# A change to a kernel

A Trainium2 kernel in Tile for eight cores. Each change is traced through the code before it is run; then its result is given, and at the end why.

## The reference

~~~python
import numpy as np
import jax
import jax.numpy as jnp
def _softmax(x, axis=-1):
    return jax.nn.softmax(x, axis=axis)
def _gelu(x):
    return jax.nn.gelu(x, approximate=True)
def _silu(x):
    return jax.nn.silu(x)
def _sigmoid(x):
    return jax.nn.sigmoid(x)
def _layernorm(x, axis=-1, eps=1e-05):
    m = jnp.mean(x, axis=axis, keepdims=True)
    v = jnp.var(x, axis=axis, keepdims=True)
    return (x - m) / jnp.sqrt(v + eps)
def _scatter_add(tgt, idx, src, axis=0):
    return tgt.at[idx].add(src)
def _segment_sum(src, seg, n):
    return jax.ops.segment_sum(src, seg, n)
kernel_name = 'mk_sandwich_d1_jaxref_r4_e679bc'
def setup_float32(seed: int=0):
    np.random.seed(seed)
    _w = jnp.asarray
    def _L0_attn_setup():
        import jax, jax.numpy as jnp
        import numpy as np
        HIDDEN = 512
        N_HEADS = 16
        HEAD_DIM = HIDDEN // N_HEADS
        BATCH = 2
        SEQ = 512
        key = jax.random.key(0)
        ks = jax.random.split(key, 9)
        std = HIDDEN ** (-0.5)
        inp = {'hidden_states': jax.random.normal(ks[0], (BATCH, SEQ, HIDDEN), dtype=jnp.float32), 'q_w': jax.random.normal(ks[1], (HIDDEN, HIDDEN), dtype=jnp.float32) * std, 'k_w': jax.random.normal(ks[2], (HIDDEN, HIDDEN), dtype=jnp.float32) * std, 'v_w': jax.random.normal(ks[3], (HIDDEN, HIDDEN), dtype=jnp.float32) * std, 'o_w': jax.random.normal(ks[4], (HIDDEN, HIDDEN), dtype=jnp.float32) * std, 'q_b': jnp.zeros((HIDDEN,), dtype=jnp.float32), 'k_b': jnp.zeros((HIDDEN,), dtype=jnp.float32), 'v_b': jnp.zeros((HIDDEN,), dtype=jnp.float32), 'o_b': jnp.zeros((HIDDEN,), dtype=jnp.float32)}
        return inp
    _L0_attn_in = _L0_attn_setup()
    def _L0_ffn_setup():
        import jax, jax.numpy as jnp
        import numpy as np
        HIDDEN = 512
        INTER = 2048
        BATCH, LOCAL_SEQ = (2, 1024)
        key = jax.random.key(0)
        k1, k2, k3 = jax.random.split(key, 3)
        h_shard = jax.random.normal(k1, (BATCH, LOCAL_SEQ, HIDDEN), dtype=jnp.float32)
        w_gate_up = jax.random.normal(k2, (2 * INTER, HIDDEN), dtype=jnp.float32) * 0.02
        w_down = jax.random.normal(k3, (HIDDEN, INTER), dtype=jnp.float32) * 0.02
        return {'h_shard': h_shard, 'w_gate_up': w_gate_up, 'w_down': w_down}
    _L0_ffn_in = _L0_ffn_setup()
    _d = {'L0_attn_hidden_states': _L0_attn_in['hidden_states'], 'L0_attn_q_w': _L0_attn_in['q_w'], 'L0_attn_k_w': _L0_attn_in['k_w'], 'L0_attn_v_w': _L0_attn_in['v_w'], 'L0_attn_o_w': _L0_attn_in['o_w'], 'L0_attn_q_b': _L0_attn_in['q_b'], 'L0_attn_k_b': _L0_attn_in['k_b'], 'L0_attn_v_b': _L0_attn_in['v_b'], 'L0_attn_o_b': _L0_attn_in['o_b'], 'L0_ffn_w_gate_up': _L0_ffn_in['w_gate_up'], 'L0_ffn_w_down': _L0_ffn_in['w_down']}
    _x0 = _d['L0_attn_hidden_states']
    _d['L0_attn_hidden_states'] = jax.random.normal(jax.random.fold_in(jax.random.key(0), 1), (2, 1024, 512), dtype=_x0.dtype)
    del _x0
    return _d
def reference_float32(L0_attn_hidden_states, L0_attn_q_w, L0_attn_k_w, L0_attn_v_w, L0_attn_o_w, L0_attn_q_b, L0_attn_k_b, L0_attn_v_b, L0_attn_o_b, L0_ffn_w_gate_up, L0_ffn_w_down):
    def _L0_attn_ref(hidden_states, q_w, k_w, v_w, o_w, q_b, k_b, v_b, o_b):
        import jax, jax.numpy as jnp
        import numpy as np
        HIDDEN = 512
        N_HEADS = 16
        HEAD_DIM = HIDDEN // N_HEADS
        BATCH = 2
        SEQ = 512
        b, s, _ = hidden_states.shape
        def proj(w, bias):
            y = hidden_states @ w.T + bias
            return y.reshape(b, s, N_HEADS, HEAD_DIM).transpose(0, 2, 1, 3)
        q = proj(q_w, q_b)
        k = proj(k_w, k_b)
        v = proj(v_w, v_b)
        scale = 1.0 / jnp.sqrt(jnp.float32(HEAD_DIM))
        scores = jnp.einsum('bhqd,bhkd->bhqk', q, k) * scale
        qi = jnp.arange(s)[:, None]
        ki = jnp.arange(s)[None, :]
        scores = jnp.where(ki > qi, -jnp.inf, scores)
        attn = jax.nn.softmax(scores.astype(jnp.float32), axis=-1).astype(q.dtype)
        out = jnp.einsum('bhqk,bhkd->bhqd', attn, v)
        out = out.transpose(0, 2, 1, 3).reshape(b, s, HIDDEN)
        return out @ o_w.T + o_b
    def _L0_ffn_ref(h_shard, w_gate_up, w_down):
        import jax, jax.numpy as jnp
        import numpy as np
        HIDDEN = 512
        INTER = 2048
        BATCH, LOCAL_SEQ = (2, 1024)
        batch, local_seq, hidden = h_shard.shape
        gate_up = jnp.einsum('bsh,oh->bso', h_shard, w_gate_up)
        gate, up = jnp.split(gate_up, 2, axis=-1)
        h = jax.nn.silu(gate) * up
        out = jnp.einsum('bsi,hi->bsh', h, w_down)
        return out
    x = L0_attn_hidden_states
    x = x + _layernorm(_L0_attn_ref(_layernorm(x, axis=-1), L0_attn_q_w, L0_attn_k_w, L0_attn_v_w, L0_attn_o_w, L0_attn_q_b, L0_attn_k_b, L0_attn_v_b, L0_attn_o_b), axis=-1)
    x = x + _layernorm(_L0_ffn_ref(_layernorm(x, axis=-1), L0_ffn_w_gate_up, L0_ffn_w_down), axis=-1)
    return x
_drawn_inputs = setup_float32
def setup_float32(seed=0):
    import zlib
    import numpy as np
    out = dict(_drawn_inputs(seed))
    spreads = {'L0_attn_q_b': (0.0, 0.1),
     'L0_attn_k_b': (0.0, 0.1),
     'L0_attn_v_b': (0.0, 0.1),
     'L0_attn_o_b': (0.0, 0.1)}
    factors = {}
    for name, (base, spread) in spreads.items():
        noise = np.random.default_rng([zlib.crc32(name.encode()), seed]).standard_normal(out[name].shape)
        drawn = base * np.exp(spread * noise) if base else spread * noise
        out[name] = jnp.asarray(drawn.astype(out[name].dtype))
    for name, factor in factors.items():
        out[name] = (out[name] * factor).astype(out[name].dtype)
    return out
def setup_inputs():
    return {k: jnp.asarray(v).astype(jnp.bfloat16) for k, v in setup_float32(0).items()}
def reference(**inputs):
    out = reference_float32(**{k: v.astype(jnp.float32) for k, v in inputs.items()})
    return jax.tree.map(lambda v: v.astype(jnp.bfloat16), out)
~~~

## The kernel

This version passes the check below.

~~~python
from concourse import mybir, bass
from concourse.libnrt import PhysicalAddress, get_dma_mask_from_physical, logical_to_physical_core_id
ET = mybir.EngineType
ALU = mybir.AluOpType
AF = mybir.ActivationFunctionType
BF = mybir.dt.bfloat16
F32 = mybir.dt.float32
EPS = 1e-5
SCALE = 1.0 / (32.0 ** 0.5)
GROUPS = [list(range(8))]
def input_shard_spec():
    r8 = ("core_a", "core_b", "hbm")
    j4 = ("core_b", "hbm")
    return {
        "L0_attn_hidden_states": ("core_a", None, None),
        "L0_attn_q_w": (j4, None),
        "L0_attn_k_w": (j4, None),
        "L0_attn_v_w": (j4, None),
        "L0_attn_q_b": (j4,),
        "L0_attn_k_b": (j4,),
        "L0_attn_v_b": (j4,),
        "L0_attn_o_w": (r8, None),
        "L0_ffn_w_gate_up": (r8, None),
        "L0_ffn_w_down": (None, r8),
    }
def peer_of(arm, rank):
    base = arm.logical - arm.logical % 8
    ph = logical_to_physical_core_id(base + rank, node_id_4=arm.node_id_4, trn_type="TRN2")
    return ph, PhysicalAddress.from_phys(ph)
def kernel(tc, ins, outs):
    nc = tc.nc
    x_in = ins["L0_attn_hidden_states"]
    out = outs[0]
    with (
        tc.sbuf_pool(name="const", bufs=1) as cp,
        tc.sbuf_pool(name="work", bufs=2) as wp,
        tc.sbuf_pool(name="pp", bufs=12) as ppool,
        tc.psum_pool(name="big", bufs=2) as big,
        tc.psum_pool(name="acc", bufs=1) as accp,
        tc.manual_schedule(),
    ):
        xt = cp.tile([128, 8, 512], BF, name="xt")
        xown = cp.tile([128, 2, 512], BF, name="xown")
        xs = cp.tile([128, 2, 512], BF, name="xs")
        wq_raw = cp.tile([128, 3, 512], BF, name="wq_raw")
        o_raw = cp.tile([64, 512], BF, name="o_raw")
        gu_raw = cp.tile([128, 4, 512], BF, name="gu_raw")
        d_raw = cp.tile([128, 4, 256], BF, name="d_raw")
        qb = cp.tile([128, 1], BF, name="qb")
        kb = cp.tile([128, 1], BF, name="kb")
        qb32 = cp.tile([128, 1], F32, name="qb32")
        kb32 = cp.tile([128, 1], F32, name="kb32")
        vb = cp.tile([128, 128], BF, name="vb")
        ob = cp.tile([1, 512], BF, name="ob")
        ident = cp.tile([128, 128], BF, name="ident")
        trim = cp.tile([128, 128], BF, name="trim")
        ones = cp.tile([128, 128], BF, name="ones")
        onesj = cp.tile([128, 4, 32], BF, name="onesj")
        sel = cp.tile([128, 4, 4, 32], BF, name="sel")
        eps = cp.tile([128, 1], F32, name="eps")
        mhalf = cp.tile([128, 4], F32, name="mhalf")
        wqkvT = cp.tile([128, 3, 4, 128], BF, name="wqkvT")
        wa_snd = cp.tile([128, 256 + 1024], BF, name="wa_snd")
        wa = cp.tile([128, 8, 256 + 1024], BF, name="wa")
        wb_snd = cp.tile([128, 1024], BF, name="wb_snd")
        wbf = cp.tile([128, 8, 1024], BF, name="wbf")
        d_snd = cp.tile([128, 1024], BF, name="d_snd")
        wdf = cp.tile([128, 8, 1024], BF, name="wdf")
        o_snd = wa_snd[:, :256].rearrange("p (h c) -> p h c", h=4)
        wo = wa[:, :, :256].rearrange("p r (h c) -> p r h c", h=4)
        wgu = [w.rearrange("p r (q h c) -> p q r h c", q=2, h=4) for w in (wa[:, :, 256:], wbf[:])]
        wd = wdf[:].rearrange("p r (b h) -> p r b h", b=2)
        xnT = [cp.tile([128, 4, 4, 128], BF, name=f"xnT{t}") for t in range(2)]
        qT = [cp.tile([128, 512], BF, name=f"qT{t}") for t in range(2)]
        kT = [cp.tile([128, 512], BF, name=f"kT{t}") for t in range(2)]
        vv = [cp.tile([128, 4, 128], BF, name=f"vv{t}") for t in range(2)]
        at_snd = [cp.tile([128, 4, 128], BF, name=f"at_snd{t}") for t in range(2)]
        at_rcv = [cp.tile([128, 4, 128], BF, name=f"at_rcv{t}") for t in range(2)]
        fin = [[cp.tile([128, 256], BF, name=f"fin{t}{c}") for c in range(2)] for t in range(2)]
        fall = [[[cp.tile([128, 4, 256], BF, name=f"fall{t}{c}{b}") for b in range(2)] for c in range(2)] for t in range(2)]
        xv = x_in[0].rearrange("(n p) f -> p n f", p=128)
        guv = ins["L0_ffn_w_gate_up"].rearrange("(a p) h -> p a h", p=128)
        for n in range(4):
            nc.sync.dma_start(out=xt[:, n], in_=xv[:, n])
        for n in (0, 1):
            nc.sync.dma_start(out=wq_raw[:, n, :], in_=ins[f"L0_attn_{'qkv'[n]}_w"][:, :])
        nc.sync.dma_start(out=gu_raw[:, 0:2], in_=guv[:, 0:2])
        nc.sync.dma_start(out=o_raw[:], in_=ins["L0_attn_o_w"][:, :])
        for n in (4, 6):
            nc.sync.dma_start(out=xt[:, n : n + 2], in_=xv[:, n : n + 2])
        nc.sync.dma_start(out=wq_raw[:, 2, :], in_=ins["L0_attn_v_w"][:, :])
        nc.sync.dma_start(out=qb[:], in_=ins["L0_attn_q_b"].rearrange("(p o) -> p o", o=1))
        nc.sync.dma_start(out=kb[:], in_=ins["L0_attn_k_b"].rearrange("(p o) -> p o", o=1))
        nc.sync.dma_start(out=vb[:], in_=ins["L0_attn_v_b"].rearrange("(o f) -> o f", o=1).to_broadcast([128, 128]))
        nc.sync.dma_start(out=gu_raw[:, 2:4], in_=guv[:, 2:4])
        nc.sync.dma_start(out=d_raw[:], in_=ins["L0_ffn_w_down"].rearrange("(a p) i -> p a i", p=128))
        nc.sync.dma_start(out=ob[:], in_=ins["L0_attn_o_b"].rearrange("(o f) -> o f", o=1))
        pid = nc.sync.partition_id()
        xo = x_in[0].rearrange("(t k p) f -> k p t f", t=2, k=4, p=128)
        nc.sync.dma_start(out=xown[:], in_=xo[bass.ds(pid % 4, 1)].rearrange("k p t f -> p (k t) f"))
        nc.vector.memset(ones[:], 1.0)
        nc.vector.memset(mhalf[:], -0.5)
        nc.vector.memset(eps[:], EPS)
        nc.scalar.preload_act_table_set("exp_and_others")
        nc.gpsimd.memset(ident[:], 0.0)
        nc.gpsimd.affine_select(out=ident[:], in_=ident[:], compare_op=ALU.not_equal, fill=1.0, base=0, pattern=[[-1, 128]], channel_multiplier=1)
        nc.gpsimd.memset(trim[:], 1.0)
        nc.gpsimd.affine_select(out=trim[:], in_=trim[:], compare_op=ALU.is_ge, fill=0.0, base=0, pattern=[[1, 128]], channel_multiplier=-1)
        nc.gpsimd.memset(sel[:], 0.0)
        nc.gpsimd.affine_select(out=sel[:], in_=sel[:], compare_op=ALU.not_equal, fill=1.0, base=0, pattern=[[-1, 4], [-32, 4], [0, 32]], channel_multiplier=1)
        nc.gpsimd.memset(onesj[:], 0.0)
        for j in range(4):
            nc.gpsimd.memset(onesj[:].rearrange("p j (a b) -> p j a b", b=4)[:, j, :, j], 1.0)
        def warm_up(tile, n):
            for _ in range(n):
                nc.tensor.matmul(tile, ones[:], ones[:].unsqueeze(1).to_broadcast([128, 4, 128]), start=True, stop=True)
        def stats(src, tag):
            st = wp.tile([128, 6], F32, name=f"st_{tag}")
            mv = wp.tile([128, 2], F32, name=f"mv_{tag}")
            rs = wp.tile([128, 1], F32, name=f"rs_{tag}")
            ve = wp.tile([128, 1], F32, name=f"ve_{tag}")
            nc.vector.bn_stats(st[:], src)
            nc.vector.bn_aggr(mv[:], st[:])
            nc.vector.tensor_scalar(ve[:], mv[:, 1:2], EPS, None, ALU.add)
            nc.gpsimd.tensor_tensor(rs[:], ve[:], mhalf[:, 0:1], ALU.pow)
            return mv, rs
        def transposes(srcs, width, tag="big"):
            pt = (big if tag == "big" else accp).tile([128, 8, 128], BF, name="pt", tag=tag)
            for i, s in enumerate(srcs):
                nc.tensor.transpose(pt[:, i, :width], s, ident[: s.shape[0], : s.shape[0]])
            return pt[:, : len(srcs), :width]
        def exchange_attention(cc, t, sem):
            for arm in tc.SwitchCoreId([ET.Pool], n=128):
                r = arm.logical % 8
                tr = []
                for k in range(4):
                    _, pa = peer_of(arm, r // 4 * 4 + k)
                    tr.append(bass.RemoteDMATransfer(
                        dma_engine_mask=0xF << (4 * k), srcs=[at_snd[t][:, k]],
                        dsts=[bass.Dst(at_rcv[t][:, r % 4], rid=pa.rid, pnc=pa.pnc, write_sem=sem.sem)]))
                cc.remote_dma_fused(tr)
            cc.wait_inc(sem, 16, acquire=[at_rcv[t][:]])
        def to_rank0(cc, t, sems):
            for arm in tc.SwitchCoreId([ET.Pool], n=128):
                r = arm.logical % 8
                ph, pa = peer_of(arm, 0)
                mask = get_dma_mask_from_physical(int(arm) % 128, ph)
                for c in range(2):
                    sem = sems[(2 * (r // 4) + c) % len(sems)].sem
                    cc.remote_dma_fused([bass.RemoteDMATransfer(
                        dma_engine_mask=mask, srcs=[fin[t][c][:]],
                        dsts=[bass.Dst(fall[t][c][r // 4][:, r % 4], rid=pa.rid, pnc=pa.pnc, write_sem=sem)])])
                if r == 0:
                    n = [sum(get_dma_mask_from_physical(peer_of(arm, 4 * b + k)[0], ph).bit_count() for k in range(4)) for b in range(2)]
                    if len(sems) == 1:
                        cc.wait_inc(sems[0], 2 * sum(n), acquire=[f[:] for fc in fall[t] for f in fc])
                    else:
                        for c in range(2):
                            for b in range(2):
                                cc.wait_inc(sems[2 * b + c], n[b], acquire=[fall[t][c][b][:]])
        st0 = cp.tile([128, 8, 6], F32, name="st0")
        mv0 = cp.tile([128, 8, 2], F32, name="mv0")
        ve0 = cp.tile([128, 8], F32, name="ve0")
        rs0 = cp.tile([128, 8], F32, name="rs0")
        junk = cp.tile([128, 512], BF, name="junk")
        ex2 = cp.tile([128, 8], F32, name="ex2")
        msq = cp.tile([128, 8], F32, name="msq")
        xns = cp.tile([128, 8, 512], BF, name="xns")
        with tc.collective(replica_groups=GROUPS, shared_outs=[t[:] for t in (wa, wbf, wdf, *at_rcv, *fall[0][0], *fall[0][1])], sems=6) as cc:
            s_wa, s_at0, s_wb, s_wd, s_at1, s_out = cc.sems
            wt = big.tile([128, 512], F32, name="wt", tag="big")
            warm_up(wt[:], 9)
            def ln0_sums(n):
                nc.scalar.activation(junk[:], xt[:, n, :], AF.Identity, scale=1.0 / 512, accum_out=mv0[:, n, 0:1])
                nc.scalar.activation(junk[:], xt[:, n, :], AF.Square, scale=512.0 ** -0.5, accum_out=ex2[:, n : n + 1])
            def ln0_small(n):
                nc.vector.tensor_tensor(msq[:, n : n + 1], mv0[:, n, 0:1], mv0[:, n, 0:1], ALU.mult)
                nc.vector.scalar_tensor_tensor(ve0[:, n : n + 1], ex2[:, n : n + 1], EPS, msq[:, n : n + 1], ALU.add, ALU.subtract)
            def ln0_stats(n):
                nc.vector.bn_stats(st0[:, n, :], xt[:, n, :])
            def ln0_aggr(n):
                nc.vector.bn_aggr(mv0[:, n, :], st0[:, n, :])
            def ln0_eps(a, b):
                nc.vector.tensor_scalar(ve0[:, a:b], mv0[:, a:b, 1], EPS, None, ALU.add)
            def ln0_pow(a, b):
                nc.gpsimd.tensor_tensor(rs0[:, a:b], ve0[:, a:b], mhalf[:, : b - a], ALU.pow)
            def ln0_apply(n):
                nc.vector.tensor_scalar(xns[:, n, :], xt[:, n, :], mv0[:, n, 0:1], rs0[:, n : n + 1], ALU.subtract, ALU.mult)
            def ln0_turn(n, tag, copy):
                pt = transposes([xns[:, n + j, 128 * i : 128 * i + 128] for j in range(2) for i in range(4)], 128, tag)
                copy(xnT[n // 4][:, n % 4 : n % 4 + 2].rearrange("p j h f -> p (j h) f"), pt)
            def attn_weight(i, tag, copy):
                copy(wqkvT[:, i], transposes([wq_raw[:, i, 128 * h : 128 * h + 128] for h in range(4)], 128, tag))
            def gate_up_weight(g, tag):
                pt = transposes([gu_raw[:, 2 * g + q, 128 * h : 128 * h + 128] for q in range(2) for h in range(4)], 128, tag)
                return lambda copy: copy((wb_snd[:] if g else wa_snd[:, 256:]).rearrange("p (q c) -> p q c", c=128), pt)
            def down_weight(tag):
                pt = transposes([d_raw[:, a, 128 * b : 128 * b + 128] for b in range(2) for a in range(4)], 128, tag)
                nc.vector.tensor_copy(d_snd[:].rearrange("p (a f) -> p a f", f=128), pt)
            pqs = {}
            def proj(i, t, tag, engine, hs=range(4)):
                if 0 in hs:
                    pqs[i, t] = accp.tile([128, 512], F32, name=f"pq{i}", tag=tag)
                pq = pqs[i, t]
                for h in hs:
                    nc.tensor.matmul(pq[:], wqkvT[:, i, h, :], xnT[t][:, :, h, :], start=h == 0, stop=h == 3)
                if 3 in hs:
                    proj_out(i, t, engine)
            def late_queries(j0, j1, tag):
                pk = accp.tile([128, 512], F32, name="pk", tag=tag)
                c = slice(128 * j0, 128 * j1)
                for h in range(4):
                    nc.tensor.matmul(pk[:, c], wqkvT[:, 0, h, :], xnT[1][:, j0:j1, h, :], start=h == 0, stop=h == 3)
                nc.vector.tensor_scalar(qT[1][:, c], pk[:, c], qb32[:], None, ALU.add)
            def first_keys(j0, j1, tag):
                pk = accp.tile([128, 512], F32, name="pk", tag=tag)
                c = slice(128 * j0, 128 * j1)
                for h in range(4):
                    nc.tensor.matmul(pk[:, c], wqkvT[:, 1, h, :], xnT[0][:, j0:j1, h, :], start=h == 0, stop=h == 3)
                nc.vector.tensor_scalar(kT[0][:, c], pk[:, c], kb32[:], None, ALU.add)
            def proj_out(i, t, engine):
                if engine is None:
                    return
                pq = pqs[i, t]
                dst, bias = ((qT, qb32), (kT, kb32))[i]
                if engine is nc.scalar:
                    nc.scalar.activation(dst[t][:], pq[:], AF.Identity, bias=bias[:])
                else:
                    nc.vector.tensor_scalar(dst[t][:], pq[:], bias[:], None, ALU.add)
            pvs = {}
            def val(t, js):
                if 0 in js:
                    pvs[t] = accp.tile([128, 4, 128], F32, name="pv", tag=("po1", "ps0")[t])
                for j in js:
                    for h in range(4):
                        nc.tensor.matmul(pvs[t][:, j, :], xnT[t][:, j, h, :], wqkvT[:, 2, h, :], start=h == 0, stop=h == 3)
            def val_out(t):
                nc.vector.tensor_tensor(vv[t][:], pvs[t][:], vb[:].unsqueeze(1).to_broadcast([128, 4, 128]), ALU.add)
            steps = [(0, kts) for kts in ([0], [1], [2, 3])] + [(1, kts) for kts in ([0], [1], [2], [3], [4], [5], [6, 7])]
            accs = {}
            probs = {}
            def spans(step):
                t, kts = steps[step]
                at = 0
                for kt in kts:
                    j0 = max(0, kt - 4 * t)
                    w = 512 - 128 * j0
                    yield kt, j0, at, w
                    at += w
            def score(step, pr):
                t, kts = steps[step]
                sc = big.tile([128, 2, 512], F32, name="sc", tag="big")
                for kt, j0, at, w in spans(step):
                    for hh in range(2):
                        h = 2 * pr + hh
                        nc.tensor.matmul(sc[:, hh, at : at + w], kT[kt // 4][32 * h : 32 * h + 32, 128 * (kt % 4) : 128 * (kt % 4) + 128],
                                         qT[t][32 * h : 32 * h + 32, 128 * j0 :], start=True, stop=True)
                pt = ppool.tile([128, 2, 512], BF, name="P")
                nc.scalar.activation(pt[:, :, : at + w], sc[:, :, : at + w], AF.Exp, scale=SCALE)
                probs[step, pr] = pt
            def masks(step):
                t, kts = steps[step]
                for pr in range(2):
                    for kt, j0, at, w in spans(step):
                        if kt >= 4 * t:
                            p = probs[step, pr][:, :, at : at + 128]
                            if t:
                                nc.vector.tensor_tensor(p, p, trim[:].unsqueeze(1).to_broadcast([128, 2, 128]), ALU.mult)
                            else:
                                nc.gpsimd.affine_select(out=p, in_=p, compare_op=ALU.is_ge, fill=0.0, base=0, pattern=[[0, 2], [1, 128]], channel_multiplier=-1)
            def values(step):
                t, kts = steps[step]
                if kts[0] == 0:
                    accs[t] = (accp.tile([128, 512], F32, name="po", tag=f"po{t}"), accp.tile([128, 128], F32, name="ps", tag=f"ps{t}"))
                po, ps = accs[t]
                for kt, j0, at, w in spans(step):
                    for h in range(4):
                        nc.tensor.matmul(po[32 * h : 32 * h + 32, 128 * j0 :], vv[kt // 4][:, kt % 4, 32 * h : 32 * h + 32], probs[step, h // 2][:, h % 2, at : at + w],
                                         start=kt == 0, stop=kt == 4 * t + 3)
            def row_sums(step):
                t, kts = steps[step]
                po, ps = accs[t]
                for kt, j0, at, w in spans(step):
                    for j in range(j0, 4):
                        for h in range(4):
                            nc.tensor.matmul(ps[32 * h : 32 * h + 32, :], onesj[:, j, :], probs[step, h // 2][:, h % 2, at + 128 * (j - j0) : at + 128 * (j - j0) + 128],
                                             start=kt == 0 and j == 0, stop=kt == 4 * t + 3 and j == 3)
            def attend(step, *between):
                for pr in range(2):
                    score(step, pr)
                    for call in between[pr] if pr < len(between) else ():
                        call()
                if step < 3:
                    masks(step)
            def do(f, *args):
                return lambda: f(*args)
            recs = {}
            def invert(t):
                po, ps = accs[t]
                rec = wp.tile([128, 128], BF, name="rec")
                pc = wp.tile([128, 512], F32, name="pc")
                nc.scalar.copy(pc[:], po[:])
                with nc.allow_low_precision("probabilities are bf16"):
                    nc.vector.reciprocal(rec[:], ps[:])
                recs[t] = rec, pc
                check(t)
            flags = {}
            counts = {}
            def check(t):
                rec, _ = recs[t]
                cl = wp.tile([128, 128], BF, name="cl")
                eq = wp.tile([128, 128], BF, name="eq")
                counts[t] = wp.tile([128, 1], BF, name="cnt")
                nc.vector.tensor_scalar(cl[:], rec[:], 1e-20, 1e20, ALU.max, ALU.min)
                with nc.allow_low_precision("counts up to 128 are exact"):
                    nc.vector.scalar_tensor_tensor(eq[:], cl[:], 0.0, rec[:], ALU.add, ALU.is_equal, accum_out=counts[t][:])
            def decide(t):
                tot = accp.tile([128, 1], F32, name="tot", tag=f"ps{t}")
                nc.tensor.matmul(tot[:], ones[:], counts[t][:], start=True, stop=True)
                flag = cp.tile([128, 1], mybir.dt.int32, name=f"flag{t}")
                nc.vector.tensor_scalar(flag[:], tot[:], 16383.5, None, ALU.is_lt)
                flags[t] = flag
            def fallback(t):
                unsafe = nc.values_load(flags[t][0:1, 0:1], min_val=0, max_val=1)
                with tc.If(unsafe > 0, preferred_fallthrough_block=False):
                    bias = xns[:, 0:4, :]
                    nc.gpsimd.memset(bias, 0.0)
                    nc.gpsimd.affine_select(out=bias, in_=bias, compare_op=ALU.is_ge, fill=-3e38, base=0, pattern=[[128, 4], [-1, 512]], channel_multiplier=1)
                    heads = wp.tile([128, 4], F32, name="heads", bufs=1)
                    nc.vector.memset(heads[:], 0.0)
                    for h in range(4):
                        nc.vector.memset(heads[32 * h : 32 * h + 32, h : h + 1], 1.0)
                    att = recs[t][1]
                    nc.vector.memset(att[:], 0.0)
                    with tc.For_i(0, 4) as j:
                        with tc.For_i(0, 4) as h:
                            mine = heads[:, bass.ds(h, 1)]
                            qm = wp.tile([128, 128], BF, name="qm", bufs=1)
                            nc.vector.tensor_scalar(qm[:], qT[t][:, bass.ds(j * 128, 128)], mine, None, ALU.mult)
                            ss = wp.tile([128, 2, 512], F32, name="ss", bufs=1)
                            for g in range(t + 1):
                                sc = accp.tile([128, 512], F32, name="sc_s", tag=f"po{t}")
                                nc.tensor.matmul(sc[:], qm[:], kT[g][:], start=True, stop=True)
                                if g == t:
                                    nc.vector.tensor_tensor(ss[:, g, :], sc[:], bias[:, bass.ds(j, 1), :].rearrange("p a k -> p (a k)"), ALU.add)
                                else:
                                    nc.vector.tensor_copy(ss[:, g, :], sc[:])
                            sv = ss[:, : t + 1].rearrange("p g k -> p (g k)")
                            mx = wp.tile([128, 1], F32, name="mx", bufs=1)
                            sm = wp.tile([128, 1], F32, name="sm", bufs=1)
                            pr = wp.tile([128, 8, 128], BF, name="pr_s", bufs=1)
                            pf = pr[:, : 4 * t + 4].rearrange("p i k -> p (i k)")
                            nc.vector.tensor_reduce(mx[:], sv, mybir.AxisListType.X, ALU.max)
                            nc.vector.tensor_scalar(mx[:], mx[:], -SCALE, None, ALU.mult)
                            nc.scalar.activation(pf, sv, AF.Exp, bias=mx[:], scale=SCALE, accum_out=sm[:])
                            nc.vector.reciprocal(sm[:], sm[:])
                            nc.vector.tensor_scalar(pf, pf, sm[:], None, ALU.mult)
                            pt = accp.tile([128, 8, 128], BF, name="pt_s", tag=f"ps{t}")
                            pts = wp.tile([128, 8, 128], BF, name="pts", bufs=1)
                            for i in range(4 * t + 4):
                                nc.tensor.transpose(pt[:, i, :], pr[:, i, :], ident[:])
                            nc.vector.tensor_copy(pts[:, : 4 * t + 4], pt[:, : 4 * t + 4])
                            o = accp.tile([128, 128], F32, name="o_s", tag=f"po{t}")
                            for i in range(4 * t + 4):
                                nc.tensor.matmul(o[:], vv[i // 4][:, i % 4, :], pts[:, i, :], start=i == 0, stop=i == 4 * t + 3)
                            aj = att[:, bass.ds(j * 128, 128)]
                            nc.vector.scalar_tensor_tensor(aj, o[:], mine, aj, ALU.mult, ALU.add)
                    nc.vector.tensor_copy(at_snd[t][:].rearrange("p j f -> p (j f)"), att[:])
            def normalize(t):
                rec, pc = recs[t]
                rb = accp.tile([128, 4, 128], F32, name="rb", tag=f"ps{t}")
                for j in range(4):
                    nc.tensor.matmul(rb[:, j, :], sel[:, j].rearrange("p h d -> p (h d)"), rec[:], start=True, stop=True)
                nc.vector.tensor_tensor(at_snd[t][:].rearrange("p j f -> p (j f)"), pc[:], rb[:].rearrange("p j f -> p (j f)"), ALU.mult)
            mvx = cp.tile([128, 2, 2], F32, name="mvx")
            vxe = cp.tile([128, 2], F32, name="vxe")
            def own_stats():
                for t in range(2):
                    st = wp.tile([128, 6], F32, name="st_x")
                    nc.vector.bn_stats(st[:], xown[:, t, :])
                    nc.vector.bn_aggr(mvx[:, t, :], st[:])
                nc.vector.tensor_scalar(vxe[:], mvx[:, :, 1], EPS, None, ALU.add)
            def post_steps(t):
                po = accp.tile([128, 512], F32, name="pop", tag=f"po{t}")
                nc.tensor.matmul(po[:], ones[0:1, :], ob[:], start=True, stop=False)
                yield
                for k in range(4):
                    nc.tensor.matmul(po[:], at_rcv[t][:, k, :], wo[:, :, k, :], start=False, stop=k == 3)
                    if k == 1:
                        yield
                mv1, rs1 = stats(po[:], "b")
                cj = wp.tile([128, 512], F32, name="cj")
                cov = wp.tile([128, 1], F32, name="cov")
                nc.vector.scalar_tensor_tensor(cj[:], po[:], mv1[:, 0:1], xs[:, t, :], ALU.subtract, ALU.mult, accum_out=cov[:])
                yield
                ve = wp.tile([128, 1], F32, name="ve_c")
                rs2 = wp.tile([128, 1], F32, name="rs_c")
                c1 = wp.tile([128, 1], F32, name="c1")
                m2 = wp.tile([128, 1], F32, name="m2")
                nc.vector.scalar_tensor_tensor(ve[:], mv1[:, 1:2], rs1[:], cov[:], ALU.mult, ALU.add)
                nc.vector.tensor_tensor(c1[:], mv1[:, 0:1], rs1[:], ALU.mult)
                nc.vector.scalar_tensor_tensor(ve[:], ve[:], rs1[:], vxe[:, t : t + 1], ALU.mult, ALU.add)
                nc.gpsimd.tensor_tensor(rs2[:], ve[:], mhalf[:, 0:1], ALU.pow)
                nc.vector.tensor_tensor(m2[:], c1[:], mvx[:, t, 0:1], ALU.add)
                xr = wp.tile([128, 512], F32, name="xr")
                nc.vector.scalar_tensor_tensor(xr[:], po[:], rs1[:], xown[:, t, :], ALU.mult, ALU.add)
                yield
                xn = wp.tile([128, 512], BF, name="xn2")
                nc.vector.tensor_scalar(xn[:], xr[:], m2[:], rs2[:], ALU.subtract, ALU.mult)
                yield
                xn2T = wp.tile([128, 4, 128], BF, name="xn2T")
                pt = transposes([xn[:, 128 * i : 128 * i + 128] for i in range(4)], 128, f"po{t}")
                nc.vector.tensor_copy(xn2T[:], pt)
                x1 = wp.tile([128, 512], F32, name="x1")
                nc.gpsimd.tensor_scalar(x1[:], xr[:], c1[:], None, ALU.subtract)
                yield x1, xn2T
            acts = {}
            def gate_up(t, xn2T, p, tags=None, mid=(), hold=False):
                if p == 0:
                    acts[t] = wp.tile([128, 4, 4, 128], BF, name="act")
                if tags:
                    gu = [accp.tile([128, 4, 128], F32, name=f"pg{u}", tag=tag)[:] for u, tag in enumerate(tags)]
                else:
                    pg = big.tile([128, 2, 4, 128], F32, name="pg", tag="big")
                    gu = [pg[:, u] for u in range(2)]
                for u in range(2):
                    for rr in range(4):
                        for h in range(4):
                            nc.tensor.matmul(gu[u][:, rr, :], wgu[p // 2][:, p % 2, 4 * u + rr, h, :], xn2T[:, h, :], start=h == 0, stop=h == 3)
                    if u == 0:
                        for call in mid:
                            call()
                sg = wp.tile([128, 4, 128], F32, name="sg")
                nc.scalar.activation(sg[:], gu[0], AF.Tanh, scale=0.5)
                gus[t, p] = gu, sg
                if not hold:
                    activate(t, p)
            gus = {}
            def activate(t, p):
                gu, sg = gus[t, p]
                hg = wp.tile([128, 4, 128], F32, name="hg")
                nc.vector.scalar_tensor_tensor(hg[:], sg[:], 1.0, gu[0], ALU.add, ALU.mult)
                nc.vector.scalar_tensor_tensor(acts[t][:, p], hg[:], 0.5, gu[1], ALU.mult, ALU.mult)
            def down(t, x1, between=lambda p: None):
                act = acts[t]
                pd = [accp.tile([128, 256], F32, name=f"pd{c}", tag=f"{n}{t}") for c, n in enumerate(("po", "ps"))]
                st = wp.tile([128, 2, 6], F32, name="st_d")
                for i, (ps_, c) in enumerate((((0, 1, 2), 0), ((0, 1, 2), 1), ((3,), 0), ((3,), 1))):
                    for p in ps_:
                        for rr in range(4):
                            it = 4 * rr + p
                            nc.tensor.matmul(pd[c][:], act[:, p, rr, :], wd[:, it // 2, it % 2, 256 * c : 256 * c + 256], start=p + rr == 0, stop=p + rr == 6)
                    if ps_ == (3,):
                        nc.vector.bn_stats(st[:, c, :], pd[c][:])
                    between(i)
                mv = wp.tile([128, 2], F32, name="mv_d")
                rs = wp.tile([128, 1], F32, name="rs_d")
                nc.vector.bn_aggr(mv[:], st[:].rearrange("p c s -> p (c s)"))
                if t:
                    nc.scalar.activation(rs[:], mv[:, 1:2], AF.Sqrt, bias=eps[:])
                else:
                    ve = wp.tile([128, 1], F32, name="ve_d")
                    nc.vector.tensor_scalar(ve[:], mv[:, 1:2], EPS, None, ALU.add)
                    nc.gpsimd.tensor_tensor(rs[:], ve[:], mhalf[:, 0:1], ALU.pow)
                y = wp.tile([128, 2, 256], F32, name="y")
                def center(c):
                    nc.vector.tensor_scalar(y[:, c, :], pd[c][:], mv[:, 0:1], None, ALU.subtract)
                if t:
                    center(0)
                    nc.vector.reciprocal(rs[:], rs[:])
                def finish(c):
                    nc.vector.scalar_tensor_tensor(fin[t][c][:], y[:, c, :], rs[:], x1[:, 256 * c : 256 * c + 256], ALU.mult, ALU.add)
                for c, f in ((0, finish), (1, center), (1, finish)) if t else ((0, center), (1, center), (0, finish), (1, finish)):
                    f(c)
            def fill(tag, n):
                warm_up(accp.tile([128, 512], F32, name="fill", tag=tag)[:], n)
            ln0_sums(2)
            ln0_stats(0)
            ln0_stats(1)
            ln0_aggr(0)
            ln0_aggr(1)
            ln0_eps(0, 2)
            ln0_pow(0, 2)
            attn_weight(0, "po0", nc.scalar.copy)
            attn_weight(1, "ps0", nc.scalar.copy)
            ln0_stats(3)
            ln0_small(2)
            ln0_aggr(3)
            ln0_eps(3, 4)
            ln0_pow(2, 4)
            gate_up_weight(0, "po1")(nc.scalar.copy)
            ln0_apply(0)
            ln0_apply(1)
            ln0_turn(0, "big", nc.scalar.copy)
            ln0_apply(2)
            ln0_apply(3)
            ln0_stats(4)
            ln0_turn(2, "big", nc.vector.tensor_copy)
            nc.vector.tensor_copy(qb32[:], qb[:])
            nc.vector.tensor_copy(kb32[:], kb[:])
            attn_weight(2, "ps1", nc.scalar.copy)
            ln0_sums(5)
            nc.vector.tensor_copy(o_snd, transposes([o_raw[:, 128 * h : 128 * h + 128] for h in range(4)], 64, "ps0"))
            cc.remote_dma_broadcast_einops(wa[:], wa_snd[:], remote_sem=s_wa, repeat="R p f -> S p R f")
            cc.wait_inc(s_wa, 16, acquire=[wa[:]])
            ln0_stats(6)
            ln0_stats(7)
            proj(0, 0, "po0", nc.scalar)
            first_keys(0, 1, "po1")
            for n in (4, 6, 7):
                ln0_aggr(n)
            ln0_small(5)
            ln0_eps(4, 5)
            ln0_pow(4, 6)
            ln0_eps(6, 8)
            ln0_pow(6, 8)
            first_keys(1, 4, "ps0")
            for n in range(4, 8):
                ln0_apply(n)
            attend(0, [], [do(val, 0, (0, 1, 2, 3)), do(val_out, 0)])
            attend(1, [do(ln0_turn, 4, "ps0", nc.vector.tensor_copy)], [do(ln0_turn, 6, "po0", nc.vector.tensor_copy)])
            attend(2, [do(late_queries, 0, 2, "ps1"), do(late_queries, 2, 4, "ps0")], [do(values, 0)])
            for t in range(2):
                nc.gpsimd.tensor_scalar(xs[:, t, :], xown[:, t, :], 2.0 / 512, None, ALU.mult)
            attend(3, [do(row_sums, 0), do(values, 1), do(row_sums, 1)], [do(values, 2), do(row_sums, 2), do(invert, 0)])
            post = post_steps(0)
            made = []
            def step_post():
                made.append(next(post))
            score(4, 0)
            proj(1, 1, "ps1", None, (0, 1))
            score(4, 1)
            put_wb = gate_up_weight(1, "po1")
            decide(0)
            score(5, 0)
            normalize(0)
            proj(1, 1, "ps1", None, (2, 3))
            fallback(0)
            exchange_attention(cc, 0, s_at0)
            score(5, 1)
            proj_out(1, 1, nc.vector)
            put_wb(nc.vector.tensor_copy)
            cc.remote_dma_broadcast_einops(wbf[:], wb_snd[:], remote_sem=s_wb, repeat="R p f -> S p R f")
            cc.wait_inc(s_wb, 16, acquire=[wbf[:]])
            down_weight("ps0")
            own_stats()
            step_post()
            cc.remote_dma_broadcast_einops(wdf[:], d_snd[:], remote_sem=s_wd, repeat="R p f -> S p R f")
            cc.wait_inc(s_wd, 16, acquire=[wdf[:]])
            attend(6, [step_post], [step_post])
            attend(7, [do(values, 3), do(row_sums, 3)], [do(val, 1, (0, 1)), step_post])
            attend(8, [do(val, 1, (2, 3)), step_post], [do(values, 4), do(row_sums, 4)])
            val_out(1)
            score(9, 0)
            step_post()
            state0 = made[-1]
            values(5)
            row_sums(5)
            masks(7)
            score(9, 1)
            gate_up(0, state0[1], 0, ("po0", "ps0"), [do(masks, 8), do(masks, 9)])
            for step in (6, 7, 8, 9):
                values(step)
                row_sums(step)
            invert(1)
            gate_up(0, state0[1], 1, hold=True)
            decide(1)
            normalize(1)
            gate_up(0, state0[1], 2, mid=[do(fallback, 1), do(exchange_attention, cc, 1, s_at1), do(activate, 0, 1)])
            post = post_steps(1)
            made = []
            step_post()
            step_post()
            step_post()
            gate_up(0, state0[1], 3, mid=[step_post, step_post])
            def during(p):
                if p == 1:
                    step_post()
            down(0, state0[0], between=during)
            to_rank0(cc, 0, [s_out])
        with tc.collective(replica_groups=GROUPS, shared_outs=[f[:] for fc in fall[1] for f in fc], sems=4) as cc:
            for p in range(4):
                gate_up(1, made[-1][1], p, ("po0", "ps0") if p == 2 else None)
            nc.scalar.activation(junk[:, 0:1], eps[:], AF.Sqrt)
            down(1, made[-1][0])
            to_rank0(cc, 1, cc.sems)
        ov = out.rearrange("b (t j p) (c f) -> t c b p j f", t=2, j=4, p=128, c=2)
        for t in range(2):
            with tc.If(pid == 0):
                for c in range(2):
                    for b in range(2):
                        nc.sync.dma_start(out=ov[t, c, b], in_=fall[t][c][b][:])
~~~

## The check

Each version is built for the chip and then run in the instruction-level simulator with its race detector on. The run must end, and the outputs must be finite and agree with the reference within bounds. A version can fail by a data race, a semaphore race, a deadlock, NaN or inf, wrong values, a read of memory that it has not written, or a refusal by the build. The simulator fills memory that was never written with NaN and refuses most reads of bytes that still belong to an earlier tile. Tile gives a tile its slot at its first write; tiles of one tag take their slots in the order in which the code first writes them, while other ready work may be reordered; a deadlock over slots is found when the kernel is built. The race detector takes semaphore waits and drains, with what follows from them, as order. Queue order serves between TensorE's matmuls and transposes, except in the row-tile case below; on another engine it does not order a compute instruction's write after an earlier compute instruction's read, whatever the distance. It also counts as data races, when nothing orders them, two engines on one PSUM bank and 32-partition quadrant, reads included; two matmuls from different row tiles of one tiling mode into one bank and quadrant; and two Pool instructions in which different Q7 cores both read or both write the same 16 partitions, the cores being counted from each operand's start partition. A wait on an engine's compute instruction covers its earlier compute instructions. Most reads of SBUF or PSUM bytes last written under another tensor's name are refused, padding included.

## Change 1, to the kernel above

~~~diff
--- before.py
+++ after.py
@@ -51,7 +51,7 @@
         qb32 = cp.tile([128, 1], F32, name="qb32")
         kb32 = cp.tile([128, 1], F32, name="kb32")
         vb = cp.tile([128, 128], BF, name="vb")
-        ob = cp.tile([1, 512], BF, name="ob")
+        ob = cp.tile([128, 512], BF, name="ob")
         ident = cp.tile([128, 128], BF, name="ident")
         trim = cp.tile([128, 128], BF, name="trim")
         ones = cp.tile([128, 128], BF, name="ones")
@@ -94,7 +94,7 @@
         nc.sync.dma_start(out=vb[:], in_=ins["L0_attn_v_b"].rearrange("(o f) -> o f", o=1).to_broadcast([128, 128]))
         nc.sync.dma_start(out=gu_raw[:, 2:4], in_=guv[:, 2:4])
         nc.sync.dma_start(out=d_raw[:], in_=ins["L0_ffn_w_down"].rearrange("(a p) i -> p a i", p=128))
-        nc.sync.dma_start(out=ob[:], in_=ins["L0_attn_o_b"].rearrange("(o f) -> o f", o=1))
+        nc.sync.dma_start(out=ob[0:1, :], in_=ins["L0_attn_o_b"].rearrange("(o f) -> o f", o=1))
         pid = nc.sync.partition_id()
         xo = x_in[0].rearrange("(t k p) f -> k p t f", t=2, k=4, p=128)
         nc.sync.dma_start(out=xown[:], in_=xo[bass.ds(pid % 4, 1)].rearrange("k p t f -> p (k t) f"))
@@ -108,6 +108,7 @@
         nc.gpsimd.affine_select(out=trim[:], in_=trim[:], compare_op=ALU.is_ge, fill=0.0, base=0, pattern=[[1, 128]], channel_multiplier=-1)
         nc.gpsimd.memset(sel[:], 0.0)
         nc.gpsimd.affine_select(out=sel[:], in_=sel[:], compare_op=ALU.not_equal, fill=1.0, base=0, pattern=[[-1, 4], [-32, 4], [0, 32]], channel_multiplier=1)
+        nc.gpsimd.memset(ob[:], 0.0)
         nc.gpsimd.memset(onesj[:], 0.0)
         for j in range(4):
             nc.gpsimd.memset(onesj[:].rearrange("p j (a b) -> p j a b", b=4)[:, j, :, j], 1.0)
@@ -315,7 +316,7 @@
                 with nc.allow_low_precision("counts up to 128 are exact"):
                     nc.vector.scalar_tensor_tensor(eq[:], cl[:], 0.0, rec[:], ALU.add, ALU.is_equal, accum_out=counts[t][:])
             def decide(t):
-                tot = accp.tile([128, 1], F32, name="tot", tag=f"ps{t}")
+                tot = accp.tile([128, 1], F32, name="tot", tag=f"po{t}")
                 nc.tensor.matmul(tot[:], ones[:], counts[t][:], start=True, stop=True)
                 flag = cp.tile([128, 1], mybir.dt.int32, name=f"flag{t}")
                 nc.vector.tensor_scalar(flag[:], tot[:], 16383.5, None, ALU.is_lt)
@@ -366,12 +367,15 @@
                             aj = att[:, bass.ds(j * 128, 128)]
                             nc.vector.scalar_tensor_tensor(aj, o[:], mine, aj, ALU.mult, ALU.add)
                     nc.vector.tensor_copy(at_snd[t][:].rearrange("p j f -> p (j f)"), att[:])
+            rbs = {}
+            def spread(t):
+                rec, pc = recs[t]
+                rbs[t] = accp.tile([128, 4, 128], F32, name="rb", tag=f"ps{t}")
+                for j in range(4):
+                    nc.tensor.matmul(rbs[t][:, j, :], sel[:, j].rearrange("p h d -> p (h d)"), rec[:], start=True, stop=True)
             def normalize(t):
                 rec, pc = recs[t]
-                rb = accp.tile([128, 4, 128], F32, name="rb", tag=f"ps{t}")
-                for j in range(4):
-                    nc.tensor.matmul(rb[:, j, :], sel[:, j].rearrange("p h d -> p (h d)"), rec[:], start=True, stop=True)
-                nc.vector.tensor_tensor(at_snd[t][:].rearrange("p j f -> p (j f)"), pc[:], rb[:].rearrange("p j f -> p (j f)"), ALU.mult)
+                nc.vector.tensor_tensor(at_snd[t][:].rearrange("p j f -> p (j f)"), pc[:], rbs[t][:].rearrange("p j f -> p (j f)"), ALU.mult)
             mvx = cp.tile([128, 2, 2], F32, name="mvx")
             vxe = cp.tile([128, 2], F32, name="vxe")
             def own_stats():
@@ -382,7 +386,8 @@
                 nc.vector.tensor_scalar(vxe[:], mvx[:, :, 1], EPS, None, ALU.add)
             def post_steps(t):
                 po = accp.tile([128, 512], F32, name="pop", tag=f"po{t}")
-                nc.tensor.matmul(po[:], ones[0:1, :], ob[:], start=True, stop=False)
+                k = 128 if t else 1
+                nc.tensor.matmul(po[:], ones[:k, :], ob[:k, :], start=True, stop=False)
                 yield
                 for k in range(4):
                     nc.tensor.matmul(po[:], at_rcv[t][:, k, :], wo[:, :, k, :], start=False, stop=k == 3)
@@ -434,13 +439,16 @@
                 nc.scalar.activation(sg[:], gu[0], AF.Tanh, scale=0.5)
                 gus[t, p] = gu, sg
                 if not hold:
+                    half(t, p)
                     activate(t, p)
             gus = {}
+            hgs = {}
+            def half(t, p):
+                gu, sg = gus[t, p]
+                hgs[t, p] = wp.tile([128, 4, 128], F32, name="hg")
+                nc.vector.scalar_tensor_tensor(hgs[t, p][:], sg[:], 1.0, gu[0], ALU.add, ALU.mult)
             def activate(t, p):
-                gu, sg = gus[t, p]
-                hg = wp.tile([128, 4, 128], F32, name="hg")
-                nc.vector.scalar_tensor_tensor(hg[:], sg[:], 1.0, gu[0], ALU.add, ALU.mult)
-                nc.vector.scalar_tensor_tensor(acts[t][:, p], hg[:], 0.5, gu[1], ALU.mult, ALU.mult)
+                nc.vector.scalar_tensor_tensor(acts[t][:, p], hgs[t, p][:], 0.5, gus[t, p][0][1], ALU.mult, ALU.mult)
             def down(t, x1, between=lambda p: None):
                 act = acts[t]
                 pd = [accp.tile([128, 256], F32, name=f"pd{c}", tag=f"{n}{t}") for c, n in enumerate(("po", "ps"))]
@@ -520,6 +528,7 @@
             attend(0, [], [do(val, 0, (0, 1, 2, 3)), do(val_out, 0)])
             attend(1, [do(ln0_turn, 4, "ps0", nc.vector.tensor_copy)], [do(ln0_turn, 6, "po0", nc.vector.tensor_copy)])
             attend(2, [do(late_queries, 0, 2, "ps1"), do(late_queries, 2, 4, "ps0")], [do(values, 0)])
+            own_stats()
             for t in range(2):
                 nc.gpsimd.tensor_scalar(xs[:, t, :], xown[:, t, :], 2.0 / 512, None, ALU.mult)
             attend(3, [do(row_sums, 0), do(values, 1), do(row_sums, 1)], [do(values, 2), do(row_sums, 2), do(invert, 0)])
@@ -530,10 +539,11 @@
             score(4, 0)
             proj(1, 1, "ps1", None, (0, 1))
             score(4, 1)
+            spread(0)
+            decide(0)
+            normalize(0)
             put_wb = gate_up_weight(1, "po1")
-            decide(0)
             score(5, 0)
-            normalize(0)
             proj(1, 1, "ps1", None, (2, 3))
             fallback(0)
             exchange_attention(cc, 0, s_at0)
@@ -543,19 +553,23 @@
             cc.remote_dma_broadcast_einops(wbf[:], wb_snd[:], remote_sem=s_wb, repeat="R p f -> S p R f")
             cc.wait_inc(s_wb, 16, acquire=[wbf[:]])
             down_weight("ps0")
-            own_stats()
             step_post()
             cc.remote_dma_broadcast_einops(wdf[:], d_snd[:], remote_sem=s_wd, repeat="R p f -> S p R f")
             cc.wait_inc(s_wd, 16, acquire=[wdf[:]])
             attend(6, [step_post], [step_post])
             attend(7, [do(values, 3), do(row_sums, 3)], [do(val, 1, (0, 1)), step_post])
-            attend(8, [do(val, 1, (2, 3)), step_post], [do(values, 4), do(row_sums, 4)])
-            val_out(1)
+            score(8, 0)
+            val(1, (2, 3))
+            step_post()
+            score(8, 1)
             score(9, 0)
+            values(4)
+            row_sums(4)
             step_post()
             state0 = made[-1]
             values(5)
             row_sums(5)
+            val_out(1)
             masks(7)
             score(9, 1)
             gate_up(0, state0[1], 0, ("po0", "ps0"), [do(masks, 8), do(masks, 9)])
@@ -563,15 +577,17 @@
                 values(step)
                 row_sums(step)
             invert(1)
-            gate_up(0, state0[1], 1, hold=True)
+            gate_up(0, state0[1], 1, mid=[do(spread, 1)], hold=True)
             decide(1)
             normalize(1)
-            gate_up(0, state0[1], 2, mid=[do(fallback, 1), do(exchange_attention, cc, 1, s_at1), do(activate, 0, 1)])
+            gate_up(0, state0[1], 2, mid=[do(fallback, 1), do(exchange_attention, cc, 1, s_at1), do(half, 0, 1), do(activate, 0, 1)], hold=True)
+            half(0, 2)
             post = post_steps(1)
             made = []
             step_post()
             step_post()
             step_post()
+            activate(0, 2)
             gate_up(0, state0[1], 3, mid=[step_post, step_post])
             def during(p):
                 if p == 1:
~~~

### Trace

1. The hunks, in the diff's order.
   - `ob` grows from `[1, 512]` to `[128, 512]` in `const`. Its load now targets `ob[0:1, :]`, and a new `nc.gpsimd.memset(ob[:], 0.0)` is added among the constants.
   - `decide` takes PSUM tag `po{t}` instead of `ps{t}`.
   - `normalize` splits into `spread` (four matmuls into `rb`, tag `ps{t}`) and the multiply.
   - `post_steps` uses K = 1 for t=0 and K = 128 for t=1 in the bias matmul.
   - `activate` splits into `half` (tag `hg`) and `activate`.
   - `own_stats()` moves up to just after `attend(2, ...)`.
   - `spread(0)`, `decide(0)` and `normalize(0)` now follow `score(4, 1)`.
   - Steps 8 and 9 of attention are re-ordered, and `val_out(1)` comes later.
   - `spread(1)` enters the `mid` of gate_up p=1; p=2 is held, with `half(0, 2)` and `activate(0, 2)` placed around three `step_post()` calls.

2. The new memset. Is anything already in `ob` when it runs? In code order the sync queue is given `nc.sync.dma_start(out=ob[0:1, :], in_=ins["L0_attn_o_b"]...)`, then the `pid` and `xown` lines. Then come the vector memsets and the Pool sequence `ident`, `trim`, `sel`, and finally `nc.gpsimd.memset(ob[:], 0.0)`. The memset covers partitions 0 to 127, so it includes row 0, all 512 columns. It is the later write to row 0. Dependencies are tracked from the traced order, so this write-after-write pair gets a semaphore: the memset waits for the DMA's completion. There is therefore no race, but the order is load first, zero second. No later line loads `L0_attn_o_b`: the diff holds one such DMA and it precedes the memset. After the pair, all of `ob` is 0.0.

3. Who reads `ob`? Only `nc.tensor.matmul(po[:], ones[:k, :], ob[:k, :], start=True, stop=False)`. For t=0, k=1: `ones[0:1]` by `ob[0:1]` gives 0 in place of o_b. For t=1, k=128: the sum of 128 zero rows gives 0 as well. Every byte read has been written, and K=128 with both operands starting at partition 0 is legal. The intended sum (row 0 holding o_b, 127 zero rows) would have been right; here row 0 is zero too.

4. Is the lost bias large enough to matter? The check's setup sets `'L0_attn_o_b': (0.0, 0.1)`, so o_b is noise of spread 0.1 over 512 columns. The attention output before o_b is an average of values of roughly unit size over many keys. For late rows that is about 0.07, joined by v_b of spread 0.1, so after `o_w` it is of order 0.1. The reference then applies `_layernorm` to that sum, which scales it to unit spread. Dropping a term of the same size moves late rows by a large fraction of 1. That feeds `xr`, then the second layer norm and the output. No bf16 tolerance hides it.

5. Does the memset's wait stall something into a cycle? Pool waits for a sync-queue DMA. The sync loads before it need nothing from Pool: they write fresh `const` tiles. Pool then goes on to `onesj` and the pow instructions. It costs time only. SBUF does not grow, since a one-partition tile already reserves its 1024 bytes on all partitions.

6. PSUM tags around `decide(0)`. `invert(0)` reads `po` through `nc.scalar.copy(pc[:], po[:])` and `ps` through `nc.vector.reciprocal(rec[:], ps[:])`. `rb` then takes `ps0` and `tot` takes `po0`, each after its old tile's last reader. `normalize(0)` reads `rb` before `fallback(0)` first writes `sc_s` (`po0`) and `pt_s` (`ps0`), and `tot` is read by the flag before that. For t=1, `rb` in `ps1` and `tot` in `po1` follow `invert(1)` and precede `fallback(1)`. No tile waits on a later one.

7. The P slots. `score(9, 0)` now precedes `values(4)`. Step 3 was consumed in `attend(7, ...)`, so steps 4 to 8 hold 10 tiles and `score(9, 0)` makes 11 of 12. `values(4)`, `row_sums(4)`, `values(5)` and `row_sums(5)` free four tiles before `score(9, 1)`. It fits.

8. `val_out(1)` later: could `vv[1]` be read too early? Steps 4 and 5 have kt 1 and 2, so they use `vv[0]`; `vv[1]` is first read at step 7 (kt 4), after `val_out(1)`. `pv` keeps `ps0` until then, and the next `ps0` writer is `gate_up(0, ..., 0, ("po0", "ps0"))`, later in the code.

9. The generator counts. There are six yields. t=0 has one call after `down_weight`, two in step 6, one in step 7, one between the scores of step 8, and one before `state0`: six. t=1 has three, two in `mid`, and one in `during`: six. The loop's reuse of the name `k` after the bias matmul harms nothing.

10. The held gate_up tiles. `big` has 2 slots. p=1 is held while p=2 is written; `half(0, 1)` and `activate(0, 1)` run in the middle of p=2 and release the first. p=3 takes that one, and p=2 is released by `activate(0, 2)` before p=3. `hg` has two buffers and at most one is live. `sg` for p=1 is written before `half(0, 1)` reads it. `own_stats` earlier reads only `xown`, which a DMA filled under that name.

11. Weighing. One fault stands, and it is certain on every schedule: the memset of step 2 erases the output bias after its load. All ordering, slot and initialisation questions closed, and zeros are finite, so nothing stops the run before the comparison. The forecast is finite outputs that disagree with the reference.

Verdict before the run: it gives wrong values (chance of passing: 3 in 100).

### Result

The version gave wrong values.

~~~text
AssertionError: relative error 4.809063e-01 > 2e-2
assert 0.4809062686522626 < 0.02
~~~

## Trying a fix

Step 2 found this fault and step 4 its size: `ob` is zeroed after its load, so the relative error of 0.4809 against 2e-2 is the missing output bias. The zeros must come before the load; a memset placed directly above it keeps the 128-row operand and needs no odd start partition.

~~~diff
--- before.py
+++ after.py
@@ -95,4 +95,5 @@
         nc.sync.dma_start(out=gu_raw[:, 2:4], in_=guv[:, 2:4])
         nc.sync.dma_start(out=d_raw[:], in_=ins["L0_ffn_w_down"].rearrange("(a p) i -> p a i", p=128))
+        nc.gpsimd.memset(ob[:], 0.0)
         nc.sync.dma_start(out=ob[0:1, :], in_=ins["L0_attn_o_b"].rearrange("(o f) -> o f", o=1))
         pid = nc.sync.partition_id()
@@ -109,5 +110,4 @@
         nc.gpsimd.memset(sel[:], 0.0)
         nc.gpsimd.affine_select(out=sel[:], in_=sel[:], compare_op=ALU.not_equal, fill=1.0, base=0, pattern=[[-1, 4], [-32, 4], [0, 32]], channel_multiplier=1)
-        nc.gpsimd.memset(ob[:], 0.0)
         nc.gpsimd.memset(onesj[:], 0.0)
         for j in range(4):
~~~

The load of `ob[0:1, :]` now waits for the memset and writes last, so row 0 holds the bias and rows 1 to 127 hold zeros for both values of K. The memset is the first Pool instruction and waits for nothing, so no cycle arises, and no space is added. The moved `own_stats`, `spread` and `half` calls keep their order of readers and slots. What remains is a second fault that the wrong values hid. Chance of passing: 93 in 100.

The patched version passed the check.

The pass confirms that zeroing `ob` before its load restores the bias, and it shows no second fault behind the wrong values. The simulator's check was passed; the patched version was not run on a chip. The patch cures the fault and keeps every part of the change: the 128-row operand and the K = 128 matmul for t=1 stay, and only the place of the memset moves. The load, and the sync-queue DMA behind it, now wait for one Pool memset. `ob` has no other load or memset to mend.

## Why change 1 failed

The deciding rule comes from the code and from Tile's tracking: of two traced writes to the same bytes, those between TensorE's matmuls and transposes apart, the later one waits for the earlier and its data stays. That is why the run showed wrong values and not a race. In the kernel before change 1, `ob` had one row and the load was its only writer.

A chip would be harmed too: the semaphore fixes the same order there, and the bias is zero.

The trace in hindsight. Step 2 decided it, by setting the load and the memset in code order; steps 3 and 4 followed the zeros through both matmuls to the layer norm. The recount agrees: six yields and six calls for each t, 11 of 12 P slots after `score(9, 0)`, `vv[1]` first read at step 7. Step 4's sizes, such as 0.07, are estimates; the measured error confirms that the bias matters. The patched version moves only the memset, so its pass under the same check, in the simulator, settles the doubts of steps 6 to 10 there: tags, P slots, the later `val_out(1)` and the held gate_up tiles. It no longer has the wait of step 5, since the memset now comes before the load; the failing run itself, which reached the comparison, shows that this wait closed no cycle.

To carry over. When a change widens a tile and adds a memset to fill the new rows, check whether the memset also covers the loaded bytes. If it does, it must stand before the load in code order; placed after it, the memset is ordered last and wipes the loaded row without any race report.
